# Limit on how many routed-row scatters and gathers the Pool queue keeps in flight

A Trainium2 kernel in raw Bass, reviewed for correctness before it was run.

## The reference

~~~python
import numpy as np
import jax
import jax.numpy as jnp
def _softmax(x, axis=-1):
    return jax.nn.softmax(x, axis=axis)
def _gelu(x):
    return jax.nn.gelu(x, approximate=True)
def _silu(x):
    return jax.nn.silu(x)
def _sigmoid(x):
    return jax.nn.sigmoid(x)
def _layernorm(x, axis=-1, eps=1e-05):
    m = jnp.mean(x, axis=axis, keepdims=True)
    v = jnp.var(x, axis=axis, keepdims=True)
    return (x - m) / jnp.sqrt(v + eps)
def _scatter_add(tgt, idx, src, axis=0):
    return tgt.at[idx].add(src)
def _segment_sum(src, seg, n):
    return jax.ops.segment_sum(src, seg, n)
kernel_name = 'mk_flamingo_gated_d1_seqx_r4_f09ae3'
def setup_inputs(seed: int=0):
    np.random.seed(seed)
    _w = jnp.asarray
    def _rec_inputs():
        import jax
        import jax.numpy as jnp
        _rk = jax.random.key(seed)
        x = 7.22e-05 + 1 * jax.random.normal(jax.random.fold_in(_rk, 1), (8, 256, 256), jnp.float32)
        _lenS = 256 - jax.random.randint(jax.random.fold_in(_rk, 7), (8,), 0, max(1, 256 // 4) + 1, jnp.int32)
        _lenS2 = 77 - jax.random.randint(jax.random.fold_in(_rk, 8), (8,), 0, max(1, 77 // 4) + 1, jnp.int32)
        _ctx_1024P = jax.random.normal(jax.random.fold_in(_rk, 11), (8, 16, 256), jnp.float32)
        _ctx_1024c = jax.random.dirichlet(jax.random.fold_in(_rk, 511), 0.3 * jnp.ones((16,), jnp.float32), (8, 77))
        _ctx_1024t = jnp.einsum('bsk,bkd->bsd', _ctx_1024c, _ctx_1024P)
        _ctx_1024t = _ctx_1024t * jax.lax.rsqrt(jnp.mean(jnp.square(_ctx_1024t)) + 1e-12) * 0.953939
        ctx_1024 = 4.13588e-05 + 0.999923 * (_ctx_1024t + 0.3 * jax.random.normal(jax.random.fold_in(_rk, 611), (8, 77, 256), jnp.float32))
        _validS = jnp.arange(256)[None, :] < _lenS[:, None]
        _validS2 = jnp.arange(77)[None, :] < _lenS2[:, None]
        _causal = jnp.tril(jnp.ones((256, 256), dtype=bool))
        mask_BxS2_bf0 = jnp.logical_not(jnp.ones((8, 77), dtype=bool))
        _g = jax.random.normal(jax.random.fold_in(_rk, 9001), (2, 1), jnp.float32)
        _g = jnp.sign(_g) * jnp.maximum(jnp.abs(_g), 1.0) + (_g == 0) * 1.0
        g_xattn = _g[0]
        g_ffn = _g[1]
        return (x, ctx_1024, mask_BxS2_bf0, g_xattn, g_ffn)
    x, ctx_1024, mask_BxS2_bf0, g_xattn, g_ffn = _rec_inputs()
    def _L0_xattn_setup():
        import jax, jax.numpy as jnp
        import numpy as np
        DIM = 256
        N_HEAD = 16
        BS, QLEN, KLEN = (4, 512, 512)
        key = jax.random.key(seed)
        ks = jax.random.split(key, 12)
        s = 1.0 / np.sqrt(DIM)
        inp = {'q_in': jax.random.normal(ks[0], (BS, QLEN, DIM), jnp.float32), 'k_in': jax.random.normal(ks[1], (BS, KLEN, DIM), jnp.float32), 'v_in': jax.random.normal(ks[2], (BS, KLEN, DIM), jnp.float32), 'key_padding_mask': jnp.zeros((BS, KLEN), dtype=bool), 'Wq': jax.random.normal(ks[3], (DIM, DIM), jnp.float32) * s, 'bq': jnp.zeros((DIM,), jnp.float32), 'Wk': jax.random.normal(ks[4], (DIM, DIM), jnp.float32) * s, 'bk': jnp.zeros((DIM,), jnp.float32), 'Wv': jax.random.normal(ks[5], (DIM, DIM), jnp.float32) * s, 'bv': jnp.zeros((DIM,), jnp.float32), 'Wo': jax.random.normal(ks[6], (DIM, DIM), jnp.float32) * s, 'bo': jnp.zeros((DIM,), jnp.float32)}
        return inp
    _L0_xattn_all = _L0_xattn_setup()
    _L0_xattn_in = {k: v for k, v in _L0_xattn_all.items() if k in ('Wq', 'bq', 'Wk', 'bk', 'Wv', 'bv', 'Wo', 'bo')}
    del _L0_xattn_all
    def _L0_ffn_setup():
        import jax, jax.numpy as jnp
        import numpy as np
        TOP_K = 2
        key = jax.random.key(seed)
        ks = jax.random.split(key, 6)
        B, S, H, F, E = (4, 512, 256, 1024, 8)
        x = jax.random.normal(ks[0], (B, S, H), dtype=jnp.float32)
        gate_w = jax.random.normal(ks[1], (E, H), dtype=jnp.float32) * 0.02
        W1 = jax.random.normal(ks[2], (E, H, F), dtype=jnp.float32) * (1.0 / np.sqrt(H))
        b1 = jnp.zeros((E, F), dtype=jnp.float32)
        W2 = jax.random.normal(ks[3], (E, F, H), dtype=jnp.float32) * (1.0 / np.sqrt(F))
        b2 = jnp.zeros((E, H), dtype=jnp.float32)
        sW1 = jax.random.normal(ks[4], (H, F), dtype=jnp.float32) * (1.0 / np.sqrt(H))
        sb1 = jnp.zeros((F,), dtype=jnp.float32)
        sW2 = jax.random.normal(ks[5], (F, H), dtype=jnp.float32) * (1.0 / np.sqrt(F))
        sb2 = jnp.zeros((H,), dtype=jnp.float32)
        return {'x': x, 'gate_w': gate_w, 'W1': W1, 'b1': b1, 'W2': W2, 'b2': b2, 'sW1': sW1, 'sb1': sb1, 'sW2': sW2, 'sb2': sb2}
    _L0_ffn_all = _L0_ffn_setup()
    _L0_ffn_in = {k: v for k, v in _L0_ffn_all.items() if k in ('gate_w', 'W1', 'b1', 'W2', 'b2', 'sW1', 'sb1', 'sW2', 'sb2')}
    del _L0_ffn_all
    return {'x': x, 'ctx_1024': ctx_1024, 'mask_BxS2_bf0': mask_BxS2_bf0, 'g_xattn': g_xattn, 'g_ffn': g_ffn, 'L0_xattn_Wq': _L0_xattn_in['Wq'], 'L0_xattn_bq': _L0_xattn_in['bq'], 'L0_xattn_Wk': _L0_xattn_in['Wk'], 'L0_xattn_bk': _L0_xattn_in['bk'], 'L0_xattn_Wv': _L0_xattn_in['Wv'], 'L0_xattn_bv': _L0_xattn_in['bv'], 'L0_xattn_Wo': _L0_xattn_in['Wo'], 'L0_xattn_bo': _L0_xattn_in['bo'], 'L0_ffn_gate_w': _L0_ffn_in['gate_w'], 'L0_ffn_W1': _L0_ffn_in['W1'], 'L0_ffn_b1': _L0_ffn_in['b1'], 'L0_ffn_W2': _L0_ffn_in['W2'], 'L0_ffn_b2': _L0_ffn_in['b2'], 'L0_ffn_sW1': _L0_ffn_in['sW1'], 'L0_ffn_sb1': _L0_ffn_in['sb1'], 'L0_ffn_sW2': _L0_ffn_in['sW2'], 'L0_ffn_sb2': _L0_ffn_in['sb2']}
def reference(x, ctx_1024, mask_BxS2_bf0, g_xattn, g_ffn, L0_xattn_Wq, L0_xattn_bq, L0_xattn_Wk, L0_xattn_bk, L0_xattn_Wv, L0_xattn_bv, L0_xattn_Wo, L0_xattn_bo, L0_ffn_gate_w, L0_ffn_W1, L0_ffn_b1, L0_ffn_W2, L0_ffn_b2, L0_ffn_sW1, L0_ffn_sb1, L0_ffn_sW2, L0_ffn_sb2):
    import jax
    import jax.numpy as jnp
    def _L0_xattn_ref(q_in, k_in, v_in, key_padding_mask, Wq, bq, Wk, bk, Wv, bv, Wo, bo):
        import jax, jax.numpy as jnp
        import numpy as np
        DIM = 256
        N_HEAD = 16
        BS, QLEN, KLEN = (4, 512, 512)
        bs, q_len, _ = q_in.shape
        k_len = k_in.shape[1]
        h = N_HEAD
        d = DIM // h
        q = (q_in @ Wq + bq).reshape(bs, q_len, h, d).transpose(0, 2, 1, 3)
        k = (k_in @ Wk + bk).reshape(bs, k_len, h, d).transpose(0, 2, 1, 3)
        v = (v_in @ Wv + bv).reshape(bs, k_len, h, d).transpose(0, 2, 1, 3)
        score = jnp.einsum('bhqd,bhkd->bhqk', q, k) / jnp.sqrt(jnp.float32(d))
        mask = key_padding_mask[:, None, None, :]
        score = jnp.where(mask, jnp.float32(-1e+30), score)
        attn = jax.nn.softmax(score, axis=-1)
        out = jnp.einsum('bhqk,bhkd->bhqd', attn, v).transpose(0, 2, 1, 3).reshape(bs, q_len, DIM)
        return out @ Wo + bo
    def _L0_ffn_ref(x, gate_w, W1, b1, W2, b2, sW1, sb1, sW2, sb2):
        import jax, jax.numpy as jnp
        import numpy as np
        TOP_K = 2
        B, S, H = x.shape
        E = gate_w.shape[0]
        x_flat = x.reshape(-1, H)
        logits = x_flat @ gate_w.T
        probs = jax.nn.softmax(logits.astype(jnp.float32), axis=-1)
        top_w, sel = jax.lax.top_k(probs, TOP_K)
        top_w = top_w / jnp.sum(top_w, axis=-1, keepdims=True)
        combine = jnp.sum(jax.nn.one_hot(sel, E, dtype=top_w.dtype) * top_w[..., None], axis=1)
        combine = combine.astype(x.dtype)
        h = jax.nn.gelu(jnp.einsum('th,ehf->tef', x_flat, W1) + b1[None], approximate=False)
        y = jnp.einsum('tef,efh->teh', h, W2) + b2[None]
        out = jnp.einsum('teh,te->th', y, combine)
        sh = jax.nn.gelu(x_flat @ sW1 + sb1, approximate=False)
        out = out + sh @ sW2 + sb2
        return out.reshape(B, S, H)
    x = x + jnp.tanh(g_xattn[0]) * _L0_xattn_ref(_layernorm(x, axis=-1), ctx_1024, ctx_1024, mask_BxS2_bf0, L0_xattn_Wq, L0_xattn_bq, L0_xattn_Wk, L0_xattn_bk, L0_xattn_Wv, L0_xattn_bv, L0_xattn_Wo, L0_xattn_bo)
    x = x + jnp.tanh(g_ffn[0]) * _L0_ffn_ref(_layernorm(x, axis=-1), L0_ffn_gate_w, L0_ffn_W1, L0_ffn_b1, L0_ffn_W2, L0_ffn_b2, L0_ffn_sW1, L0_ffn_sb1, L0_ffn_sW2, L0_ffn_sb2)
    return x
_drawn_inputs = setup_inputs
def setup_inputs(seed=0):
    import zlib
    import numpy as np
    out = dict(_drawn_inputs(seed))
    spreads = {'L0_xattn_bq': (0.0, 0.1),
     'L0_xattn_bk': (0.0, 0.1),
     'L0_xattn_bv': (0.0, 0.1),
     'L0_xattn_bo': (0.0, 0.1),
     'L0_ffn_b1': (0.0, 0.1),
     'L0_ffn_b2': (0.0, 0.1),
     'L0_ffn_sb1': (0.0, 0.1),
     'L0_ffn_sb2': (0.0, 0.1)}
    factors = {}
    for name, (base, spread) in spreads.items():
        noise = np.random.default_rng([zlib.crc32(name.encode()), seed]).standard_normal(out[name].shape)
        drawn = base * np.exp(spread * noise) if base else spread * noise
        out[name] = jnp.asarray(drawn.astype(out[name].dtype))
    for name, factor in factors.items():
        out[name] = (out[name] * factor).astype(out[name].dtype)
    return out
~~~

## The kernel before

This version passed the check below.

Parts that the change does not touch are left out, as marked.

~~~python
from contextlib import ExitStack
import concourse.bass as bass
from concourse import mybir
F32 = mybir.dt.float32
F32R = mybir.dt.float32r
BF16 = mybir.dt.bfloat16
I32 = mybir.dt.int32
U8 = mybir.dt.uint8
ALU = mybir.AluOpType
ACT = mybir.ActivationFunctionType
AX_X = mybir.AxisListType.X
P = 128
EPS = 1e-5
MASKED = -4e30
FAR = 99.0
def each(engine, first, end, body):
    if end - first == 1:
        body(first)
    elif end > first:
        with engine.Fori(first, end) as i:
            body(i)
def in_pairs(engine, first, end, body):
    turns = (end - first) // 2
    if turns:
        with engine.Fori(0, turns) as n:
            for u in range(2):
                body(2 * n + (first + u), (first + u) % 2)
    if (end - first) % 2:
        body(end - 1, (end - 1) % 2)
def gated_cross_attention_and_moe(
    nc, x, ctx, mask, g_xattn, g_ffn, Wq, bq, Wk, bk, Wv, bv, Wo, bo,
    gate_w, W1, b1, W2, b2, sW1, sb1, sW2, sb2, out,
):
    B, SQ, D = x.shape
    SK = ctx.shape[1]
    H = 16
    DH = D // H
    E, _, F = W1.shape
    NT = B * SQ // P
    TB = SQ // P
    C = D // P
    FC = F // P
    HC = H // C
    CTX = B * SK
    SCALE = float(DH) ** -0.5
    HK = H * SK
    CHUNKS, NPAIR = [], 0
    for j in range(0, HK, P):
        h0, h1 = j // SK, (min(j + P, HK) - 1) // SK + 1
        CHUNKS.append((h0, h1, NPAIR, min(P, HK - j)))
        NPAIR += h1 - h0
    NCH = len(CHUNKS)
    PARTS = ((0, 4), (4, 8), (8, NCH))
    FIRST = 3
    SPREAD = ((0, NCH // 2), (NCH // 2, NCH))
    assert (P, TB, C, HC * DH) == (128, 2, 2, P) and MASKED * SCALE == -1e30
    TOP = 2
    NA = NT // 2 + 1
    NB = NT - NA
    NR = (TOP * NT * P + E * (P - 1)) // P
    TILES = NA + NR + NB
    R0, R1 = NA, NA + NR
    PH = E + 2
    rows = nc.dram_tensor("routed_x", (NR * P, D), F32, kind="Internal").ap()
    routed_y = nc.dram_tensor("routed_y", (NR * P, D), F32, kind="Internal").ap()
    x_v = x.rearrange("b (j p) d -> p (b j) d", p=P)
    out_v = out.rearrange("b (j p) d -> p (b j) d", p=P)
    ctx_v = ctx.rearrange("b k d -> (b k) d")
    rows_v = rows.rearrange("(t p) d -> t p d", p=P)
    y_v = routed_y.rearrange("(t p) d -> t p d", p=P)
    chunked = lambda w: w.rearrange("(c p) n -> p c n", p=P)
    W1_v = W1.rearrange("e (c p) f -> e p c f", p=P)
    W2_v = W2.rearrange("e (c p) h -> e p c h", p=P)
    with ExitStack() as stack:
        def sb(name, shape, dt=F32, where=stack):
            return where.enter_context(nc.sbuf_tensor(name, shape, dt))
        def sem(name):
            return stack.enter_context(nc.semaphore(name))
        xres = sb("xres", [P, NT, D])
        x2 = sb("x2", [P, NT, D])
        w1h = sb("w1h", [P, 2, C, F], F32R)
        w1l = sb("w1l", [P, 2, C, F], F32R)
        w2hl = sb("w2hl", [P, 2, FC, 2 * D], F32R)
        b1bc = sb("b1bc", [P, 2, F])
        b2bc = sb("b2bc", [P, 2, D])
        stage1 = sb("stage1", [P, C, F])
        stage2 = sb("stage2", [P, FC, D])
        ident = sb("ident", [P, P])
        ones = sb("ones", [P, P], BF16)
        before = sb("before", [P, P], BF16)
        earlier = sb("earlier", [P, E, E])
        iota_i = sb("iota_i", [P, E], I32)
        iota_far = sb("iota_far", [P, E])
        zeros = sb("zeros", [P, D])
        zeros_bf = sb("zeros_bf", [1, H * (DH + 1)], BF16)
        ones_bf = sb("ones_bf", [1, P], BF16)
        eps = sb("eps", [P, 1])
        neg_eps = sb("neg_eps", [P, 1])
        one_half = sb("one_half", [P, 1])
        gates = sb("gates", [P, 2])
        tgate = sb("tgate", [P, 2])
        logits = sb("logits", [P, NT, E])
        slot = sb("slot", [P, TOP, NT], I32)
        share = sb("share", [P, TOP, NT])
        phase_of = sb("phase_of", [1, TILES], I32)
        first_tile = sb("first_tile", [1, PH], I32)
        first_half = sb("first_half", [1, PH], I32)
        xrow = sb("xrow", [P, 2, D])
        xTh = sb("xTh", [P, C, P], F32R)
        xTl = sb("xTl", [P, C, P], F32R)
        hid = sb("hid", [P, 2, F // 2])
        attn = ExitStack()
        a = lambda name, shape, dt=F32: sb(name, shape, dt, attn)
        wq, wo = (a(n, [P, C, D]) for n in ("wq", "wo"))
        bqT, bkT = a("bqT", [P, C]), a("bkT", [P, C])
        bv_bc, bo_bc = a("bv_bc", [P, D]), a("bo_bc", [P, D])
        gate_r = a("gate_r", [E, D])
        gateT = a("gateT", [P, C, E])
        headmask = a("headmask", [P, HC])
        mask_u8 = a("mask_u8", [1, CTX], U8)
        mask_bf = a("mask_bf", [1, CTX], BF16)
        NCT = (CTX + P - 1) // P
        front = a("front", [P, NCT * D])
        ctx_r = front[:].rearrange("p (t d) -> p t d", d=D)
        kTh = a("kTh", [P, C, CTX], F32R)
        kTl = a("kTl", [P, C, CTX], F32R)
        kdh = a("kdh", [P, 2, C, HC, SK], F32R)
        kdl = a("kdl", [P, 2, C, HC, SK], F32R)
        vals = x2[0:SK].rearrange("k t d -> k (t d)")[:, NT * D - B * H * (DH + 1):].rearrange(
            "k (b h d) -> k b h d", b=B, d=DH + 1)
        copies = a("copies", [SK, 3, SK])
        pairmask = a("pairmask", [P, NPAIR])
        spread_v = a("spread_v", [P, B, NPAIR, DH + 1])
        early = spread_v[:].rearrange("p b n d -> p (b n d)")
        ctxT = early[:, 0:C * CTX].rearrange("p (c n) -> p c n", c=C)
        wk, wv = (early[:, C * CTX + n * C * D:C * CTX + (n + 1) * C * D].rearrange("p (c n) -> p c n", c=C)
                  for n in range(2))
        stats = a("stats", [P, NT, 6])
        mv = a("mv", [P, NT, 2])
        lnv = a("lnv", [P, NT])
        rstd = a("rstd", [P, NT])
        nw = a("nw", [P, 3, NT])
        xn = a("xn", [P, D])
        xnT = a("xnT", [P, C, P])
        qTh = a("qTh", [P, C, P], F32R)
        qTl = a("qTl", [P, C, P], F32R)
        smax = a("smax", [P, H])
        prob = front[:, 0:H * SK].rearrange("p (h k) -> p h k", k=SK)
        probT = a("probT", [P, NCH, P])
        rsum = a("rsum", [P, H])
        o_n = a("o_n", [P, D])
        oT = a("oT", [P, C, P])
        st2 = a("st2", [P, 6])
        mv2 = a("mv2", [P, 2])
        lnv2 = a("lnv2", [P, 1])
        r2 = a("r2", [P, 1])
        nw2 = a("nw2", [P, 4])
        x2row = a("x2row", [P, D])
        x2T = a("x2T", [P, C, P])
        attn.close()
        hTh = sb("hTh", [P, FC, P], F32R)
        hTl = sb("hTl", [P, FC, P], F32R)
        yrow = sb("yrow", [P, D])
        ysum = sb("ysum", [P, D])
        gath = sb("gath", [P, NT, TOP, D])
        TE = [P, NT, E]
        tile_i = sb("tile_i", [1, TILES, PH - 1], I32)
        tile_f = sb("tile_f", [1, TILES, PH - 1])
        top = sb("top", [P, TOP, NT])
        pick = sb("pick", [P, TOP, NT])
        hot = sb("hot", [P, TOP, NT, E])
        rt = sb("rt", TE)
        lg2 = sb("lg2", TE)
        chosen = sb("chosen", [P, NT + 1, E], BF16)
        place = sb("place", TE)
        cnt_i = sb("cnt_i", [P, 2, E], I32)
        etiles = sb("etiles", [P, E])
        etri = sb("etri", [P, E, E])
        ebase = sb("ebase", [P, E])
        starts = sb("starts", [1, PH])
        started = sb("started", [1, TILES, PH - 1])
        phase_f = sb("phase_f", [1, TILES])
        onplace = sb("onplace", [P, TOP, NT, E])
        posf = sb("posf", [P, TOP, NT])
        lead = sb("lead", [P, 2, NT])
        half = sb("half", [P, 2, NT])
        ps = stack.enter_context(nc.psum_tensor("ps", [P, 8, 512], F32))
        HG = (6, 6, 4)
        p_s12 = ps[:, 0:2, 0:HG[0] * SK].rearrange("p n (h k) -> p n h k", k=SK)
        p_s3 = ps[:, 2, 0:HG[2] * SK].rearrange("p (h k) -> p h k", k=SK)
        H12 = HG[0] + HG[1]
        score_parts = ((0, 0, 6, 0, 0), (0, 6, 8, 1, 0), (1, 0, 4, 1, 2 * SK), (1, 4, 8, 2, 0))
        part_bank = (3, 4, 3)
        spread_bank = (6, 7, 3, 4, 6, 7, 6, 6)
        p_in = ps[:, 5, 0:D]
        p_l = ps[:, 5, 0:E]
        p_wo = ps[:, 6, 0:D]
        p_o = ps[:, 7, 0:H * (DH + 1)].rearrange("p (h d) -> p h d", d=DH + 1)
        k_banks, v_banks = (0, 1, 2, 7), (3, 4, 6, 7)
        p_h = ps[:, 0:2, :]
        p_hT = ps[:, 2:4, :].rearrange("p n (c q) -> p n c q", q=P)
        p_y = ps[:, 4, :]
        p_x = ps[:, 5, 0:D].rearrange("p (c q) -> p c q", q=P)
        p_place = ps[:, 7, 0:(NT + 1) * E].rearrange("p (t e) -> p t e", e=E)
        names = """consts copies_set x_in0 x_in1 ctx_in wk_in wv_in wq_in wo_in bk_in bq_in mask_in gate_w_in bv_in bo_in zero_set rows_zeroed gate_tanh
            ctxT_ps ctxT_sb kT_ps kT_sb kT_lo gates_in v_ps v_sb mask_set gT_ps gT_sb
            ln_stats ln_mv ln_log ln_rstd ln_newton far_set
            kd_ready xn_ready xnT_ps xnT_sb q_ps q_hi q_sb s_ps s_max p_sub p_exp pt_ps pt_sb pv_part v_spread_ps v_spread
            o_sum o_norm oT_ps oT_sb wo_ps x1_mid x1_done st2_done mv2_done ln2_log r2_done
            nw_a nw_b nw_c nw_d x2_ready x2_out x2T_ps x2T_sb l_ps l_sb
            route tiles_set chosen_set rank_ps share_in share_tanh tables_set slots_set scattered
            stage1_in stage2_in b1_in b2_in w1h_in w2h_in split_w1 split_w2 w1_ready w2_ready
            xT_ps xT_hi xT_lo h_ps h_add h_act hT_ps hT_hi hT_lo y_ps y_mid y_sum y_done y_stored
            g_mid out_ready out_stored""".split()
        S = {n: sem(n) for n in names}
        xrow_in = [sem(f"xrow_in{n}") for n in range(2)]
        g_in = [sem(f"g_in{j}") for j in range(NT // 2)]
        block = stack.enter_context(nc.Block())
        def met(engine):
            engine.wait_ge(S["zero_set"], 1)
        @block.sync
        def _(sp):
# ... lines 223 to 248 left out
            SHARE = -(-NR // NB)
            for n in range(NB):
                keep_x2(NA + n)
                part = rows_v[n * SHARE:min((n + 1) * SHARE, NR)]
                sp.dma_start(part.rearrange("t p d -> p t d"), zeros[:].unsqueeze(1).to_broadcast(
                    [P, part.shape[0], D])).then_inc(S["rows_zeroed"], 16)
            in_pairs(sp, 2, R0, lambda i, parity: load_rows(i, parity, "early"))
            sp.wait_ge(S["scattered"], 16 * TOP * NT)
            in_pairs(sp, R0, R1, lambda i, parity: load_rows(i, parity, "routed"))
            sp.wait_ge(S["x2_out"], 16 * NT)
            in_pairs(sp, R1, TILES, lambda i, parity: load_rows(i, parity, "late"))
            def store_out(t, n):
                sp.dma_start(out_v[:, bass.ds(t, n), :], xres[:, bass.ds(t, n), :]).then_inc(S["out_stored"], 16)
            def store_pair(j):
                sp.wait_ge(S["out_ready"], 2 * j + 2)
                store_out(2 * j, 2)
            each(sp, 0, NT // 2 - 1, store_pair)
            sp.wait_ge(S["out_ready"], NT - 1)
            store_out(NT - 2, 1)
            sp.wait_ge(S["y_done"], NT)
            store_out(NT - 1, 1)
            sp.wait_ge(S["out_stored"], 16 * (NT // 2 + 1))
            sp.wait_ge(S["rows_zeroed"], 16 * NB)
        @block.gpsimd
        def _(pool):
            def load_w1(p, src):
                pool.dma_start(stage1[:], src).then_inc(S["stage1_in"], 16)
            def load_w2(p, src):
                pool.dma_start(stage2[:], src).then_inc(S["stage2_in"], 16)
            sW1_v, sW2_v = chunked(sW1), chunked(sW2)
            pool.memset(ident[:], 0.0).then_inc(S["consts"], 1)
            pool.memset(ones[:], 1.0).then_inc(S["consts"], 1)
            pool.memset(before[:], 1.0).then_inc(S["consts"], 1)
            pool.memset(headmask[:], 1.0).then_inc(S["consts"], 1)
            pool.memset(pairmask[:], 1.0).then_inc(S["consts"], 1)
            pool.memset(earlier[:], 1.0).then_inc(S["consts"], 1)
            pool.iota(iota_i[:], pattern=[[1, E]], base=0, channel_multiplier=0).then_inc(S["consts"], 1)
            pool.wait_ge(S["consts"], 7)
            pool.affine_select(out=ident[:], in_=ident[:], compare_op=ALU.not_equal, fill=1.0, base=0,
                               pattern=[[-1, P]], channel_multiplier=1).then_inc(S["consts"], 1)
            pool.affine_select(out=before[:], in_=before[:], compare_op=ALU.is_gt, fill=0.0, base=0,
                               pattern=[[1, P]], channel_multiplier=-1).then_inc(S["consts"], 1)
            pool.affine_select(out=headmask[:], in_=headmask[:], compare_op=ALU.is_ge, fill=0.0, base=0,
                               pattern=[[-DH, HC]], channel_multiplier=1).then_inc(S["consts"], 1)
            for j, (h0, h1, pair, _) in enumerate(CHUNKS):
                m = pairmask[:, pair:pair + h1 - h0]
                ge = pool.affine_select(out=m, in_=m, compare_op=ALU.is_ge, fill=0.0, base=j * P - h0 * SK,
                                        pattern=[[-SK, h1 - h0]], channel_multiplier=1)
            ge.then_inc(S["consts"], 1)
            pool.affine_select(out=earlier[:], in_=earlier[:], compare_op=ALU.is_gt, fill=0.0, base=0,
                               pattern=[[1, E], [-1, E]], channel_multiplier=0).then_inc(S["consts"], 1)
            pool.wait_ge(S["consts"], 12)
            pool.affine_select(out=headmask[:], in_=headmask[:], compare_op=ALU.is_ge, fill=0.0, base=DH - 1,
                               pattern=[[DH, HC]], channel_multiplier=-1).then_inc(S["consts"], 1)
            for j, (h0, h1, pair, _) in enumerate(CHUNKS):
                m = pairmask[:, pair:pair + h1 - h0]
                le = pool.affine_select(out=m, in_=m, compare_op=ALU.is_ge, fill=0.0, base=(h0 + 1) * SK - 1 - j * P,
                                        pattern=[[SK, h1 - h0]], channel_multiplier=-1)
            le.then_inc(S["consts"], 1)
            pool.dma_start(bv_bc[:], bv.partition_broadcast(P)).then_inc(S["bv_in"], 16)
            pool.dma_start(gate_r[:], gate_w).then_inc(S["gate_w_in"], 16)
            pool.dma_start(bo_bc[:], bo.partition_broadcast(P)).then_inc(S["bo_in"], 16)
            pool.wait_ge(S["consts"], 14)
            pool.wait_ge(S["x_in1"], 16)
            load_w1(0, sW1_v)
            load_w2(0, sW2_v)
            def key_diag(b):
                pool.wait_ge(S["kT_lo"], C if (b + 1) * SK <= CTX // 2 else 2 * C)
                if b >= 2:
                    pool.wait_ge(S["s_ps"], TB * (b - 1))
                for c in range(C):
                    for whole, part in ((kTh, kdh), (kTl, kdl)):
                        pool.tensor_tensor(
                            part[:, b % 2, c, :, :],
                            whole[:, c, b * SK:(b + 1) * SK].bitcast(F32).unsqueeze(1).to_broadcast([P, HC, SK]),
                            headmask[:].unsqueeze(2).to_broadcast([P, HC, SK]), ALU.mult
                        ).then_inc(S["kd_ready"], 1)
            def load_hi1(s, src):
                pool.dma_start(w1h[:, bass.ds(s, 1), :, :].rearrange("p o c f -> p (o c) f"), src
                               ).then_inc(S["w1h_in"], 16)
            def load_hi2(s, src):
                pool.dma_start(w2hl[:, bass.ds(s, 1), :, 0:D].rearrange("p o c f -> p (o c) f"), src
                               ).then_inc(S["w2h_in"], 16)
            def split_w1(p, s):
                pool.wait_ge(S["stage1_in"], 16 * p + 16)
                pool.wait_ge(S["w1h_in"], 16 * p + 16)
                hi = w1h[:, bass.ds(s, 1), :, :].rearrange("p o c f -> p (o c) f")
                lo = w1l[:, bass.ds(s, 1), :, :].rearrange("p o c f -> p (o c) f")
                pool.tensor_tensor(lo, stage1[:], hi.bitcast(F32), ALU.subtract).then_inc(S["split_w1"], 1)
                met(pool)
                pool.wait_ge(S["split_w1"], p + 1)
            def split_w2(p, s):
                pool.wait_ge(S["stage2_in"], 16 * p + 16)
                pool.wait_ge(S["w2h_in"], 16 * p + 16)
                both = w2hl[:, bass.ds(s, 1), :, :].rearrange("p o c f -> p (o c) f")
                pool.tensor_tensor(both[:, :, D:2 * D], stage2[:], both[:, :, 0:D].bitcast(F32),
                                   ALU.subtract).then_inc(S["split_w2"], 1)
                met(pool)
                pool.wait_ge(S["split_w2"], p + 1)
            def load_b1(s, src):
                pool.dma_start(b1bc[:, bass.ds(s, 1), :].rearrange("p o f -> p (o f)"), src).then_inc(S["b1_in"], 16)
            def load_b2(s, src):
                pool.dma_start(b2bc[:, bass.ds(s, 1), :].rearrange("p o f -> p (o f)"), src).then_inc(S["b2_in"], 16)
            def ready_1(p):
                met(pool)
                pool.wait_ge(S["b1_in"], 16 * p + 16)
                pool.sem_inc(S["w1_ready"], 1)
            def ready_2(p):
                pool.wait_ge(S["b2_in"], 16 * p + 16)
                pool.sem_inc(S["w2_ready"], 1)
            shared_b = (sb1.partition_broadcast(P), sb2.partition_broadcast(P))
            expert_b = lambda e: (b1[bass.ds(e, 1), :].rearrange("o f -> (o f)").partition_broadcast(P),
                                  b2[bass.ds(e, 1), :].rearrange("o f -> (o f)").partition_broadcast(P))
            expert_w1 = lambda e: W1_v[bass.ds(e, 1)].rearrange("o p c f -> p (o c) f")
            expert_w2 = lambda e: W2_v[bass.ds(e, 1)].rearrange("o p c f -> p (o c) f")
            pool.wait_ge(S["zero_set"], 1)
            key_diag(0)
            load_b1(0, shared_b[0])
            load_b2(0, shared_b[1])
            load_hi1(0, sW1_v)
            load_hi2(0, sW2_v)
            key_diag(1)
            split_w1(0, 0)
            load_w1(1, expert_w1(0))
            ready_1(0)
            key_diag(2)
            split_w2(0, 0)
            load_w2(1, expert_w2(0))
            ready_2(0)
            load_b1(1, expert_b(0)[0])
            load_b2(1, expert_b(0)[1])
            load_hi1(1, expert_w1(0))
            load_hi2(1, expert_w2(0))
            key_diag(3)
            split_w1(1, 1)
            load_w1(2, expert_w1(1))
            ready_1(1)
            key_diag(4)
            split_w2(1, 1)
            load_w2(2, expert_w2(1))
            ready_2(1)
            for b in range(5, B):
                key_diag(b)
            pool.wait_ge(S["l_sb"], NT)
            pool.iota(tile_i[:], pattern=[[1, TILES], [0, PH - 1]], base=0, channel_multiplier=0).then_inc(S["tiles_set"], 1)
            pool.wait_ge(S["slots_set"], 1)
            pool.wait_ge(S["rows_zeroed"], 16 * NB)
            pool.wait_ge(S["x2_out"], 16 * NT)
            for t in range(NT):
                for k in range(TOP):
                    pool.indirect_dma_start(
                        out=rows, out_offset=bass.IndirectOffsetOnAxis(ap=slot[:, k, t:t + 1], axis=0),
                        in_=x2[:, t, :], in_offset=None).then_inc(S["scattered"], 16)
            def phase(p, s, bias, here, ahead):
                first = pool.value_load(first_tile[0:1, bass.ds(p - 1, 1)], min_val=R0, max_val=R1)
                halves = pool.value_load(first_half[0:1, bass.ds(p - 1, 1)], min_val=2 * R0, max_val=2 * R1)
                met(pool)
                pool.wait_ge(S["h_add"], halves)
                load_hi1(s, here[0])
                load_b1(s, bias[0])
                split_w1(p, s)
                if ahead:
                    load_w1(p + 1, ahead[0])
                ready_1(p)
                met(pool)
                pool.wait_ge(S["y_sum"], first)
                load_hi2(s, here[1])
                load_b2(s, bias[1])
                split_w2(p, s)
                if ahead:
                    load_w2(p + 1, ahead[1])
                ready_2(p)
            pool.wait_ge(S["tables_set"], 1)
            with pool.Fori(2, E) as p:
                phase(p, p % 2, expert_b(p - 1), (expert_w1(p - 1), expert_w2(p - 1)), (expert_w1(p), expert_w2(p)))
            phase(E, E % 2, expert_b(E - 1), (expert_w1(E - 1), expert_w2(E - 1)), (sW1_v, sW2_v))
            phase(E + 1, (E + 1) % 2, shared_b, (sW1_v, sW2_v), None)
            pool.wait_ge(S["y_stored"], 16 * NR)
            for t in range(NT):
                for k in range(TOP):
                    pool.indirect_dma_start(
                        out=gath[:, t, k, :], out_offset=None, in_=routed_y,
                        in_offset=bass.IndirectOffsetOnAxis(ap=slot[:, k, t:t + 1], axis=0)
                    ).then_inc(g_in[t // 2], 16)
        @block.tensor
        def _(pe):
            mm = nc.tensor.matmul
            pe.wait_ge(S["consts"], 8)
            pe.wait_ge(S["ctx_in"], 32)
            for k in range(NCT):
                n = min(P, CTX - k * P)
                dst = ps[:, k, :]
                for c in range(C):
                    last = nc.tensor.transpose(dst[:, c * P:c * P + n], ctx_r[0:n, k, c * P:(c + 1) * P],
                                               ident[0:n, 0:n])
                last.then_inc(S["ctxT_ps"], 1)
            pe.wait_ge(S["wk_in"], 16)
            pe.wait_ge(S["ctxT_sb"], NCT)
            HALF = CTX // 2
            for n in range(2):
                for co in range(C):
                    for ci in range(C):
                        last = mm(ps[:, k_banks[C * n + co], 0:HALF], wk[:, ci, co * P:(co + 1) * P],
                                  ctxT[:, ci, n * HALF:(n + 1) * HALF], start=ci == 0, stop=ci == C - 1)
                    last.then_inc(S["kT_ps"], 1)
            def values(batches):
                for b in batches:
                    dst = ps[0:SK, v_banks[b // 2], :]
                    for ci in range(C):
                        last = mm(dst[:, (b % 2) * D:(b % 2 + 1) * D], ctxT[:, ci, b * SK:(b + 1) * SK], wv[:, ci, :],
                                  start=ci == 0, stop=ci == C - 1)
                    if b % 2:
                        last.then_inc(S["v_ps"], 1)
            def turn_gate():
                for c in range(C):
                    last = nc.tensor.transpose(p_in[:, c * E:(c + 1) * E], gate_r[:, c * P:(c + 1) * P],
                                               ident[0:E, 0:E])
                last.then_inc(S["gT_ps"], 1)
            def turn_rows(i, parity):
                pe.wait_ge(xrow_in[parity], 8 * (i - parity) + 16)
                for c in range(C):
                    last = nc.tensor.transpose(p_x[:, c, :], xrow[:, parity, c * P:(c + 1) * P], ident[:])
                last.then_inc(S["xT_ps"], 1)
            def turn_hidden(i):
                for n in range(2):
                    pe.wait_ge(S["h_act"], 2 * i + n + 1)
                    for c in range(FC // 2):
                        last = nc.tensor.transpose(p_hT[:, n, c, :], hid[:, n, c * P:(c + 1) * P], ident[:])
                    last.then_inc(S["hT_ps"], 1)
            def up(i, p, s):
                pe.wait_ge(S["w1_ready"], p + 1)
                pe.wait_ge(S["xT_lo"], i + 1)
                for n in range(2):
                    if not isinstance(i, int) or i >= 1:
                        pe.wait_ge(S["h_add"], 2 * i - 1 + n)
                    part = lambda w, c: w[:, bass.ds(s, 1), c, n * (F // 2):(n + 1) * (F // 2)].rearrange(
                        "p o f -> p (o f)")
                    for c in range(C):
                        mm(p_h[:, n, :], xTh[:, c, :], part(w1l, c), start=c == 0, stop=False)
                        mm(p_h[:, n, :], xTh[:, c, :], part(w1h, c), start=False, stop=False)
                        last = mm(p_h[:, n, :], xTl[:, c, :], part(w1h, c), start=False, stop=c == C - 1)
                    last.then_inc(S["h_ps"], 1)
            def down(i, p, s):
                pe.wait_ge(S["w2_ready"], p + 1)
                if not isinstance(i, int) or i >= 1:
                    pe.wait_ge(S["y_sum"], i)
                for c in range(FC):
                    if c % (FC // 2) == 0:
                        pe.wait_ge(S["hT_lo"], 2 * i + 1 + c // (FC // 2))
                    part = lambda n: w2hl[:, bass.ds(s, 1), c, 0:n].rearrange("p o f -> p (o f)")
                    mm(p_y, hTh[:, c, :], part(2 * D), start=c == 0, stop=False)
                    last = mm(p_y[:, 0:D], hTl[:, c, :], part(D), start=False, stop=c == FC - 1)
                last.then_inc(S["y_ps"], 1)
            def norm_in(t, bank=p_wo):
                pe.wait_ge(S["xn_ready"], t + 1)
                for c in range(C):
                    last = nc.tensor.transpose(bank[:, c * P:(c + 1) * P], xn[:, c * P:(c + 1) * P], ident[:])
                last.then_inc(S["xnT_ps"], 1)
            def queries(t):
                pe.wait_ge(S["xnT_sb"], t + 1)
                for co in range(C):
                    for ci in range(C):
                        last = mm(p_in[:, co * P:(co + 1) * P], wq[:, ci, co * P:(co + 1) * P], xnT[:, ci, :],
                                  start=ci == 0, stop=ci == C - 1)
                last.then_inc(S["q_ps"], 1)
            def scores(t):
                if not isinstance(t, int) or t >= 1:
                    pe.wait_ge(S["p_sub"], t)
                pe.wait_ge(S["q_sb"], t + 1)
                b = t // TB
                pe.wait_ge(S["kd_ready"], 2 * C * (b + 1))
                for c, h0, h1, n, col in score_parts:
                    dst = ps[:, n, col:col + (h1 - h0) * SK]
                    for q, keys in ((qTh, kdl), (qTh, kdh), (qTl, kdh)):
                        mm(dst, q[:, c, :], keys[:, bass.ds(b % 2, 1), c, h0:h1, :].rearrange("p o h k -> p (o h k)"),
                           start=keys is kdl, stop=False)
                    masked = mask_bf[0:1, bass.ds(b * SK, SK)].unsqueeze(1).to_broadcast([1, h1 - h0, SK])
                    last = mm(dst, ones_bf[0:1, :], masked, start=False, stop=True)
                last.then_inc(S["s_ps"], 1)
            def spread(q):
                pair, (j0, j1) = q // 2, SPREAD[q % 2]
                first = CHUNKS[j0][2]
                wide = CHUNKS[j1 - 1][2] + CHUNKS[j1 - 1][1] - CHUNKS[j1 - 1][0] - first
                out_v = ps[:, spread_bank[q], 0:2 * wide * (DH + 1)].rearrange("p (b n d) -> p b n d", b=2, d=DH + 1)
                for j in range(j0, j1):
                    h0, h1, at, n = CHUNKS[j]
                    key0 = j * P % SK
                    last = mm(out_v[0:n, :, at - first:at - first + h1 - h0, :],
                              copies[:].rearrange("k o q -> k (o q)")[:, key0:key0 + n],
                              vals[:, 2 * pair:2 * pair + 2, h0:h1, :], start=True, stop=True)
                last.then_inc(S["v_spread_ps"], 1)
            def turn_probs(t, g):
                if g == 0:
                    pe.wait_ge(S["p_exp"], t + 1)
                    if not isinstance(t, int) or t >= 1:
                        pe.wait_ge(S["pt_sb"], 3 * t)
                if g == 2:
                    pe.wait_ge(S["pt_sb"], 3 * t + 1)
                j0, j1 = PARTS[g]
                for j in range(j0, j1):
                    n = CHUNKS[j][3]
                    last = nc.tensor.transpose(ps[0:n, part_bank[g], (j - j0) * P:(j - j0 + 1) * P],
                                               front[:, j * P:j * P + n], ident[:])
                last.then_inc(S["pt_ps"], 1)
            def attend(t, j0, j1):
                if j0 == 0:
                    if not isinstance(t, int) or t >= 1:
                        pe.wait_ge(S["o_norm"], t)
                    mm(p_o, zeros_bf[:, 0:P], zeros_bf[:].rearrange("o (h d) -> o h d", d=DH + 1),
                       start=True, stop=False)
                g = [n for n, (a0, a1) in enumerate(PARTS) if a0 < j1 <= a1][0]
                pe.wait_ge(S["pt_sb"], 3 * t + g + 1)
                for j in range(j0, j1):
                    h0, h1, at, n = CHUNKS[j]
                    last = mm(p_o[:, h0:h1, :], probT[0:n, j, :],
                              spread_v[0:n, bass.ds(t // TB, 1), at:at + h1 - h0, :].rearrange("k o n d -> k (o n) d"),
                              start=False, stop=j == NCH - 1)
                if j1 == PARTS[g][1]:
                    last.then_inc(S["pv_part"], 1)
            def turn_heads(t):
                pe.wait_ge(S["o_norm"], t + 1)
                if not isinstance(t, int) or t >= 1:
                    pe.wait_ge(S["x1_mid"], t)
                for c in range(C):
                    last = nc.tensor.transpose(p_wo[:, c * P:(c + 1) * P], o_n[:, c * P:(c + 1) * P], ident[:])
                last.then_inc(S["oT_ps"], 1)
            def project(t):
                pe.wait_ge(S["oT_sb"], t + 1)
                for c in range(C):
                    last = mm(p_wo, oT[:, c, :], wo[:, c, :], start=c == 0, stop=c == C - 1)
                last.then_inc(S["wo_ps"], 1)
# ... lines 580 to 842 left out
        def _(dve):
# ... lines 844 to 1050 left out
            dve.wait_ge(S["far_set"], 1)
            for k in range(TOP):
                lg = (logits, lg2)[k]
                then(dve.tensor_reduce(top[:, k, :], lg[:], AX_X, ALU.max))
# ... lines 1055 to 1086 left out
            def combine(t):
                dve.wait_ge(g_in[t // 2], 16 * 2 * TOP)
                dve.wait_ge(S["y_done"], min(t + 1, NT - 1))
                for k in range(TOP):
                    if k == 1:
                        dve.wait_ge(S["g_mid"], t + 1)
                    stt(xres[:, t, :], gath[:, t, k, :], share[:, k, t:t + 1], xres[:, t, :], ALU.mult, ALU.add
                        ).then_inc(S["g_mid"] if k == 0 else S["out_ready"], 1)
            COMBINED = ((), (0, 1), (2, 3, 4), (5, 6, 7), (8, 9, 10), (11, 12), (13, 14, 15))
# ... lines 1096 to 1110 left out
            def slots():
# ... lines 1112 to 1117 left out
                then(stt(place[:], ebase[:].unsqueeze(1).to_broadcast([P, NT, E]), float(P), p_place[:, 0:NT, :],
                         ALU.mult, ALU.add))
                then(tt(onplace[:], hot[:], place[:].unsqueeze(1).to_broadcast([P, TOP, NT, E]), ALU.mult))
                then(dve.tensor_reduce(posf[:], onplace[:], AX_X, ALU.add))
                dve.tensor_copy(slot[:], posf[:]).then_inc(S["slots_set"], 1)
# ... lines 1123 to 1151 left out
_INS = ['x', 'ctx_1024', 'mask_BxS2_bf0', 'g_xattn', 'g_ffn', 'L0_xattn_Wq', 'L0_xattn_bq', 'L0_xattn_Wk',
        'L0_xattn_bk', 'L0_xattn_Wv', 'L0_xattn_bv', 'L0_xattn_Wo', 'L0_xattn_bo', 'L0_ffn_gate_w', 'L0_ffn_W1',
        'L0_ffn_b1', 'L0_ffn_W2', 'L0_ffn_b2', 'L0_ffn_sW1', 'L0_ffn_sb1', 'L0_ffn_sW2', 'L0_ffn_sb2']
def kernel(**inputs):
# ... lines 1156 to 1161 left out
    for name in _INS:
        a = np.ascontiguousarray(inputs[name])
        arrays[f"in_{name}"] = a
        args.append(nc.dram_tensor(f"in_{name}", a.shape, mb.dt.from_np(a.dtype), kind="ExternalInput").ap())
    shape = inputs["x"].shape
    args.append(nc.dram_tensor("out_0", shape, mb.dt.float32, kind="ExternalOutput").ap())
# ... lines 1168 to 1171 left out
~~~

## The change

The kernel scatters 32 row tiles into `routed_x` and later gathers 32 tiles of `routed_y` through indirect DMAs on the Pool queue. Until now all of each group were issued back to back. The change introduces `IN_FLIGHT = 2` and makes Pool wait, before each indirect DMA, until the one issued two earlier has landed. This keeps the number of outstanding software-generated transfers small, and it reuses the completion semaphores `scattered` and `g_in` that already exist.

~~~diff
--- before.py
+++ after.py
@@ -54,8 +54,9 @@
     FIRST = 3
     SPREAD = ((0, NCH // 2), (NCH // 2, NCH))
     assert (P, TB, C, HC * DH) == (128, 2, 2, P) and MASKED * SCALE == -1e30
     TOP = 2
+    IN_FLIGHT = 2
     NA = NT // 2 + 1
     NB = NT - NA
     NR = (TOP * NT * P + E * (P - 1)) // P
     TILES = NA + NR + NB
@@ -395,8 +396,10 @@
             pool.wait_ge(S["rows_zeroed"], 16 * NB)
             pool.wait_ge(S["x2_out"], 16 * NT)
             for t in range(NT):
                 for k in range(TOP):
+                    if TOP * t + k >= IN_FLIGHT:
+                        pool.wait_ge(S["scattered"], 16 * (TOP * t + k - IN_FLIGHT + 1))
                     pool.indirect_dma_start(
                         out=rows, out_offset=bass.IndirectOffsetOnAxis(ap=slot[:, k, t:t + 1], axis=0),
                         in_=x2[:, t, :], in_offset=None).then_inc(S["scattered"], 16)
             def phase(p, s, bias, here, ahead):
@@ -425,8 +428,11 @@
             phase(E + 1, (E + 1) % 2, shared_b, (sW1_v, sW2_v), None)
             pool.wait_ge(S["y_stored"], 16 * NR)
             for t in range(NT):
                 for k in range(TOP):
+                    landed = TOP * t + k - IN_FLIGHT
+                    if landed >= 0:
+                        pool.wait_ge(g_in[landed // (2 * TOP)], 16 * (landed % (2 * TOP) + 1))
                     pool.indirect_dma_start(
                         out=gath[:, t, k, :], out_offset=None, in_=routed_y,
                         in_offset=bass.IndirectOffsetOnAxis(ap=slot[:, k, t:t + 1], axis=0)
                     ).then_inc(g_in[t // 2], 16)
~~~

## The check

The check is the build for the chip, then a run in the instruction-level simulator with its race detector on. The run must end, and the outputs must be finite and agree with the reference within bounds. The ways it can end:

A. it passes
B. a data race: two accesses to the same memory (SBUF, PSUM or DRAM) that nothing orders, a PSUM bank conflict among them
C. a semaphore race: a wait that different increments can meet, or an increment or clear that is not ordered with a wait and can change what the wait sees
D. deadlock or hang: instructions wait on each other for ever, whether the build finds the cycle, the simulator stops, or the run times out
E. NaN or inf turns up in an output or on the way
F. wrong values: finite, but they differ from the reference by more than the check allows
G. a read of memory that was never written or still holds another tile's data, or an access out of bounds
H. the build refuses the kernel: no space, an operand or instruction that the hardware rules do not allow, or a check of the builder such as low-precision accumulation
I. the chip stops the program with an error

## The review, before the run

Sizes: NT = 8·256/128 = 16 and TOP = 2, so there are 32 scatters and 32 gathers. NR = (4096 + 1016)//128 = 39, and `g_in` holds 8 semaphores with four gathers each.

**Reachability.** Before scatter n (n ≥ 2), Pool waits for `16 * (n - 1)`. By then n scatters have been issued, worth 16n. The last wait is 480 against 496 issued, so every scatter wait can be met. For gathers, DMA number `landed` has t = landed//2 and increments `g_in[t // 2]`, which is `g_in[landed // 4]`. The waited index is therefore the right one, and `16 * (landed % 4 + 1)` never exceeds what has been issued. Pool waits only on its own earlier DMAs, so no cycle appears.

**Meaning of the waits.** This is the doubtful place. Before scatter 2, scatters 0 and 1 are both outstanding on `S["scattered"]`, and Pool waits for 16. Either one's increment can supply that 16. Before scatter 3 the wait is for 32 with scatters 0, 1 and 2 issued, so any two will do. The wait before scatter 2 did not establish that scatter 0 was the one that landed, so the ambiguity carries forward. All 30 scatter waits have this form: the threshold is one DMA short of what has been issued.

The gathers repeat it. Before gather 2, `g_in[0]` ≥ 16 is asked with gathers 0 and 1 in flight. Next comes ≥ 32 with three issued, then ≥ 48 with four issued. Only `landed % 4 == 3` asks for 64, which needs all four increments of that semaphore. That makes 7 exact waits and 23 ambiguous ones.

Sharing the Pool queue does not repair this. The Trainium skill's page "DMA: Bandwidth & Descriptors" says that a DMA's 16 counts come from engines that finish independently. It adds that a later DMA's early counts can satisfy a wait meant for an earlier one, and it asks for one semaphore per in-flight slot.

**How the older code behaves.** The visible partial-progress waits avoid this pattern. `xrow_in` is split by parity. `stage1_in`, `w1h_in` and `b1_in` have one load outstanding, since `split_w1` or `ready_1` waits before the next load. `ctx_in`, `rows_zeroed`, `x2_out`, `y_stored` and `scattered` are waited on at a full total. `combine` waits for 64 on `g_in[t // 2]`, the full count. The two new waits are the first visible ones to take a partial count from a semaphore with two DMAs in flight.

**Memory ordering.** Nothing depends on the new waits for data. SP still waits for `16 * TOP * NT` = 512 before reading routed rows, and `combine` still waits for 64. Each gather has its own slice `gath[:, t, k, :]`. The sources `x2` and `slot` are already guarded by `slots_set` and `x2_out`. Zero-fill precedes the scatters through `rows_zeroed`, and `y_stored` precedes the gathers. If the waits pass early, only the throttle is looser, so wrong values or stale reads are unlikely.

**Other points found safe.**
- The condition is evaluated in Python inside unrolled `range` loops, so no register value is compared.
- No tensor, bank, dtype or shape changes, and no semaphore is added.
- Pool reaches `phase` later, but SP and the routed rows do not need Pool between scatters.
- Numerics are untouched.

The least trusted line is `pool.wait_ge(S["scattered"], 16 * (TOP * t + k - IN_FLIGHT + 1))`, with its `g_in` twin next. The first place a detector can object is the wait for 16 before scatter 2. Two alternating semaphores, or a limit of one, would make the counts exact. A pass remains possible if the detector treats completions of one Pool queue as ordered.

Chances: A 0.25, B 0.02, C 0.68, D 0.02, E 0.003, F 0.007, G 0.005, H 0.01, I 0.005.

Forecast: C

## The result

The version failed with a semaphore race.

~~~text
SemaphoreRace: Pool (I-377) waits for semaphore $180 scattered >= 16, which can be met by Pool (I-371) (incremented it to 16) and also by Pool (I-374) (incremented it to 32): on hardware the wait may pass after either.
~~~

## The repair

A later version passed the same check. Against the failing version:

~~~diff
--- before.py
+++ after.py
@@ -49,19 +49,19 @@
         h0, h1 = j // SK, (min(j + P, HK) - 1) // SK + 1
         CHUNKS.append((h0, h1, NPAIR, min(P, HK - j)))
         NPAIR += h1 - h0
     NCH = len(CHUNKS)
     PARTS = ((0, 4), (4, 8), (8, NCH))
     FIRST = 3
     SPREAD = ((0, NCH // 2), (NCH // 2, NCH))
     assert (P, TB, C, HC * DH) == (128, 2, 2, P) and MASKED * SCALE == -1e30
     TOP = 2
-    IN_FLIGHT = 2
+    IN_FLIGHT = 1
     NA = NT // 2 + 1
     NB = NT - NA
     NR = (TOP * NT * P + E * (P - 1)) // P
     TILES = NA + NR + NB
     R0, R1 = NA, NA + NR
     PH = E + 2
     rows = nc.dram_tensor("routed_x", (NR * P, D), F32, kind="Internal").ap()
     routed_y = nc.dram_tensor("routed_y", (NR * P, D), F32, kind="Internal").ap()
     x_v = x.rearrange("b (j p) d -> p (b j) d", p=P)
~~~

## Why

**The fault.** The cause is the new scatter wait together with `IN_FLIGHT = 2`:

`pool.wait_ge(S["scattered"], 16 * (TOP * t + k - IN_FLIGHT + 1))`

Write n = `TOP * t + k`. Every scatter adds 16 to the one semaphore `scattered`. Scatters 0 and 1 are issued with no wait, because the guard needs n ≥ 2. Before scatter 2 (t = 1, k = 0) the wait is for 16 · (2 − 2 + 1) = 16. Two DMAs are outstanding by then, so the semaphore is on its way to 32.

A count of 16 is meant to say "scatter 0 has landed". The counter does not record which DMA supplied the counts, and nothing orders one engine's share of scatter 1 after another engine's share of scatter 0. A mixture of engine counts from both scatters could make the 16 while some engine is still writing its share of scatter 0.

The tool says the same: I-377 waits for `scattered >= 16`, which I-371 (to 16) or I-374 (to 32) can meet. Only n = 2 gives a threshold of 16, so I-377 belongs to the trip t = 1, k = 0. I-371 and I-374 are the first two scatters.

Later trips have the same shape. Before scatter n the threshold is 16(n − 1) while 16n has been issued, always one DMA short. The gather loop has the same fault by arithmetic, except where `landed % 4` is 3. There the threshold of 64 needs all four increments of that `g_in` semaphore. The tool's message names only the scatter wait.

**The repair.** Only the constant changes, to `IN_FLIGHT = 1`. Both loops read it.

- Scatters: before scatter n ≥ 1 the wait is for 16n, and exactly n scatters have been issued. Every increment issued so far is needed, so the wait has a single meaning.
- Gathers: `landed` is now n − 1. The wait on `g_in[landed // 4]` is for 16 · (landed % 4 + 1), which is all that has been issued on that semaphore. For n = 4, `landed` is 3 and the wait is for 64 on `g_in[0]`.

This cures the ambiguity and does not merely hide it: after each wait, every earlier DMA of the group has provably landed. The price is that the group runs strictly one DMA at a time, so the overlap that two in flight would have given is lost. The diff has no other changed line.

**What is not settled.** The evidence does not show whether the gather waits at two in flight would have been reported on their own, though the counts say 23 of the 30 are ambiguous (not run). Keeping two in flight with two semaphores alternating by parity, each with one DMA outstanding, should also be exact (not run). Deleting the waits gives back the earlier version, which passed. The runs give no timing, so the cost of the repair is unknown.

## On a chip

On a chip the wait can pass before scatter 0 has landed: the Trainium skill's page "DMA: Bandwidth & Descriptors" says that two DMAs in flight on one semaphore can fill each other's count. From the code, the harm here would be only a looser limit on outstanding DMAs, because data readers still wait for full totals (`16 * TOP * NT` on `scattered`, `16 * 2 * TOP` on `g_in`), and the earlier version issued all the scatters with no such waits and passed the simulator. No chip run is shown.

## The review in hindsight

The review was right, and named the exact wait. The deciding step was to compare the threshold with what had been issued, and not only to ask whether it could be reached: "Before scatter 2, scatters 0 and 1 are both outstanding on `S["scattered"]`, and Pool waits for 16." That is the instance in the tool's message.

It also answered the tempting escape, that one Pool queue implies completion order, by a skill page, while leaving open that the detector might accept it, and it separated the ambiguous count from the data ordering, which kept B and F low. Its suggestion that "a limit of one, would make the counts exact" is the repair that passed. Its count of 7 exact and 23 ambiguous gather waits holds up under the arithmetic, though no run reported on the gathers.

## What to carry to other kernels

When a throttle is added to a stream of DMAs that share one semaphore, compare each wait's threshold with the total issued on that semaphore at that point. If the threshold is lower and more than one DMA may be outstanding, counts from different DMAs may meet it, and sharing a queue does not order their completions. Either wait for everything issued so far, or give each in-flight slot its own semaphore, and check that at each wait no more than one DMA is outstanding on it. A wait that no data depends on is still checked.
